# A change to a kernel

A Trainium2 kernel in raw Bass. Each change is traced through the code before it is run; then its result is given, and at the end why.

## The inputs

The reference program's inputs, by name, type and shape:

~~~text
x: float32 [8, 128, 512]
ctx_4096: float32 [8, 128, 512]
mask_BxSxS2_ff1: float32 [8, 128, 128]
L0_attn_Wq: float32 [512, 512]
L0_attn_bq: float32 [512]
L0_attn_Wk: float32 [512, 512]
L0_attn_bk: float32 [512]
L0_attn_Wv: float32 [512, 512]
L0_attn_bv: float32 [512]
L0_attn_Wo: float32 [512, 512]
L0_attn_bo: float32 [512]
L0_xattn_wq: float32 [512, 4096]
L0_xattn_wk: float32 [512, 1024]
L0_xattn_wv: float32 [512, 1024]
L0_xattn_wo: float32 [4096, 512]
L0_ffn_gate_qweight: int32 [64, 1376]
L0_ffn_gate_scales: float16 [4, 1376]
L0_ffn_gate_zeros: int32 [4, 172]
L0_ffn_up_qweight: int32 [64, 1376]
L0_ffn_up_scales: float16 [4, 1376]
L0_ffn_up_zeros: int32 [4, 172]
L0_ffn_down_qweight: int32 [172, 512]
L0_ffn_down_scales: float16 [11, 512]
L0_ffn_down_zeros: int32 [11, 64]
~~~

## The kernel

This version passes the check below. Parts that the changes do not touch are left out, as marked.

~~~python
from contextlib import ExitStack
import numpy as np
import concourse.bass as bass
from concourse import mybir
ALU = mybir.AluOpType
ACT = mybir.ActivationFunctionType
AX_X = mybir.AxisListType.X
F32 = mybir.dt.float32
F16 = mybir.dt.float16
BF16 = mybir.dt.bfloat16
I32 = mybir.dt.int32
U16 = mybir.dt.uint16
P = 128
NB, S, D = 8, 128, 512
# ... lines 15 to 18 left out
BH = HALF // S
# ... lines 20 to 22 left out
G, QH, DK = 8, 4, 128
INTER, GS, PACK = 1376, 128, 8
NI = -(-INTER // P)
# ... lines 26 to 32 left out
E_P = 8
# ... lines 34 to 37 left out
BLOCKS = NK * NHALF
TILES1 = 2 * BH
STEPS1 = BLOCKS * TILES1
FIRST = -TILES1 - 4
PAIRED = (0, 1), (G - 2, G - 1)
ORDER = ([(0, 0), (1, 0), (0, 1), (1, 1)] + [(g, h) for g in range(2, G - 2) for h in range(NHALF)]
         + [(G - 2, 0), (G - 1, 0), (G - 2, 1), (G - 1, 1)])
T0 = STEPS1 + 8
IDLE = 16
STEPS = len(ORDER) * BH
END = T0 + STEPS
def fill_plan():
# ... lines 50 to 52 left out
    plan += [(STEPS1 - 3 + h, "q", (0, h)) for h in range(QH)]
    plan += [(STEPS1 + 1, "k", (1,)), (STEPS1 + 2, "v", (1,))]
    plan += [(STEPS1 + 3, "q", (1, 0)), (STEPS1 + 4, "q", (1, 1)), (STEPS1 + 5, "q", (1, 2))]
    plan += [(STEPS1 + 6, "o", (4,)), (STEPS1 + 7, "o", (5,)), (STEPS1 + 7, "o", (6,))]
    plan += [(T0, "o", (7,)), (T0, "t", (0, 4))]
    plan += [(T0 + 1, "q", (1, 3)), (T0 + 1, "t", (0, 5)), (T0 + 1, "t", (0, 6)), (T0 + 2, "t", (0, 7))]
    for block in range(2, len(ORDER)):
        s = T0 + BH * (block - 1) - 1
        plan += [(s, "q", (block, 0)), (s, "k", (block,)), (s + 1, "q", (block, 1)), (s + 2, "q", (block, 2)),
                 (s + 3, "q", (block, 3)), (s + 3, "v", (block,))]
    plan += [(END - 5 + b, "t", (1, b)) for b in range(4)]
    plan.sort(key=lambda fill: fill[0])
    return plan
FILLS = fill_plan()
NF = len(FILLS)
ROPES = [f for f, (_, kind, _) in enumerate(FILLS) if kind in "qk"]
# ... lines 69 to 71 left out
def quiet(t):
    return all(FILLS[f][1] == "t" for f in fills_at(t))
def find_fill(kind, *what):
    return FILLS.index(next(f for f in FILLS if f[1] == kind and f[2] == what))
def ropes_before(f):
    return sum(1 for r in ROPES if r < f)
def first_fill(g):
    return min(f for f, (_, kind, what) in enumerate(FILLS) if kind in "kvq" and ORDER[what[0]][0] == g)
def last_fill(g):
    return max(f for f, (_, kind, what) in enumerate(FILLS) if kind in "kvq" and ORDER[what[0]][0] == g)
def last_merge(g):
    return BH * BLOCK_OF[(g, NHALF - 1)] + BH - 1
def weight_plan():
    qkv = {0: [39, 41, 42, 43, 44, 45], 1: [54, 55, 57, 58, 60, 61]}
    out = {0: [50, 52, 55, 58], 1: [T0 + 2, T0 + 3, T0 + 4, T0 + 5]}
    for g in range(2, G):
        s, room = FILLS[last_fill(g - 2)][0] + 1, FILLS[first_fill(g)][0] - FILLS[last_fill(g - 2)][0] - 1
        qkv[g] = [s + p for p in range(6)] if room >= 6 else [s, s, s + 1, s + 1, s + 2, s + 2]
        s = T0 + last_merge(g - 2) + 4
        out[g] = [s + h for h in range(QH)]
    return qkv, out
QKV_SLOT, OUT_SLOT = weight_plan()
W1_SLOT = {(3, 0): 7, (3, 1): 9, (3, 2): 10}
X_SLOT = {0: 5, 1: 7, 2: 10, 3: 12}
CTX_SLOT = {(1, 0): 9, (1, 1): 11, (1, 2): 15, (1, 3): 17, (0, 0): 25, (0, 1): 27, (0, 2): 31, (0, 3): 33}
# ... lines 97 to 103 stand in the diff
GATE_UP = ([(i, 0) for i in range(4)] + [(i, 1) for i in range(4)]
           + [(i, h) for i in range(4, NI) for h in range(NHALF)])
GU_POS = {ih: n for n, ih in enumerate(GATE_UP)}
# ... lines 107 to 112 stand in the diff
                   fq, fs, fz, stack_d, tables_d, ident_d, tri_d, cosq_d, sinq_d, cosk_d, sink_d, shq_d, shz_d, out):
    with ExitStack() as ctx:
        def sem(name):
            return ctx.enter_context(nc.semaphore(name))
        def sb(name, shape, dt, stack=ctx):
            return stack.enter_context(nc.sbuf_tensor(name, shape, dt))
        bank = [ctx.enter_context(nc.psum_tensor(f"bank{i}", [P, 512], F32)) for i in range(8)]
        res = sb("res", [P, NB, D], F32)
# ... lines 121 to 128 stand in the diff
        identb = sb("identb", [P, P], BF16)
        tri = sb("tri", [P, P], BF16)
        mbias = sb("mbias", [P, NB, S], BF16)
        bcol = sb("bcol", [P, 3, NK], F32)
        bcols = sb("bcols", [P, 3, NK], F32)
        cosq = sb("cosq", [P, S], F32)
        sinq = sb("sinq", [P, S], F32)
        cosk = sb("cosk", [P, S], F32)
        sink = sb("sink", [P, S], F32)
        shq = sb("shq", [P, 1], U16)
        shz = sb("shz", [P, PACK], I32)
        rden1 = sb("rden1", [P, 2, HC], F32)
        den2 = sb("den2", [P, 2, QH], F32)
        rden2 = sb("rden2", [P, 2, QH], F32)
        lnst = sb("lnst", [P, 2, 6], F32)
        lnmv = sb("lnmv", [P, 3, 2], F32)
        lnve, lnrs = sb("lnve", [P, 3, 1], F32), sb("lnrs", [P, 3, 1], F32)
        power = sb("power", [P, 1], F32)
        def at(kb, name, shape, dt):
            with ExitStack() as place:
                if kb:
                    sb(f"under_{name}", [P, int(kb * 512)], F16, place)
                return sb(name, shape, dt, place)
        qstk = at(0, "qstk", [P, 2, 4, HALF], F16)
        kstk = at(8, "kstk", [P, 2, 2, 4, HALF], F16)
        q1h, q1l = at(24, "q1h", [P, HALF], F16), at(25, "q1l", [P, HALF], F16)
        k1h, k1l = at(26, "k1h", [P, HALF], F16), at(27, "k1l", [P, HALF], F16)
        v1h = at(28, "v1h", [P, 2, BH, HC, HD1 + 1], F16)
        v1l = at(30.25, "v1l", [P, 2, BH, HC, HD1], F16)
        onrm = at(32.25, "onrm", [P, 2, P], F32)
        oTh, oTl = at(33.5, "oTh", [P, NK, T], F16), at(41.5, "oTl", [P, NK, T], F16)
        woTh, woTl = at(49.5, "woTh", [P, NK, D], F16), at(53.5, "woTl", [P, NK, D], F16)
        xs = [at(57.5, "xs0", [P, NK, HALF], F32), at(65.5, "xs1", [P, NK, HALF], F32)]
        w1s = [at(73.5, "w1s0", [P, 3, NK, P], F32), at(65.5, "w1s1", [P, 3, NK, P], F32)]
        w1h = [at(kb, f"w1h{c}", [P, 3, NK, P], F16) for c, kb in enumerate((79.5, 85.5, 155.5, 119.5))]
        w1l = [at(kb, f"w1l{c}", [P, 3, NK, P], F16) for c, kb in enumerate((82.5, 88.5, 158.5, 127.5))]
        qkf = at(91.5, "qkf", [P, 2, HALF], F32)
        woTs = at(95.5, "woTs", [P, NK, D], F32)
        mask_f = at(103.5, "mask_f", [P, NB, S], F32)
        bo_bc = at(107.5, "bo_bc", [P, D], F32)
        tri_f = at(109.5, "tri_f", [P, P], F32)
        tz, ts = at(110, "tz", [NR, D // PACK], I32), at(110.25, "ts", [NR, D], F16)
        znb = at(111.25, "znb", [NR, D], I32)
        z1, sw = at(113.25, "z1", [NR, D], F16), at(114.25, "sw", [NR, D], F16)
        cTh, cTl = at(139.5, "cTh", [P, NK, T], F16), at(147.5, "cTl", [P, NK, T], F16)
        xqs = at(57.5, "xqs", [P, NK, QH * DK], F32)
        xks, xvs = at(65.5, "xks", [P, NK, DK], F32), at(67.5, "xvs", [P, NK, DK], F32)
        xqh, xql = at(115.5, "xqh", [P, 2, NK, QH * DK], F16), at(123.5, "xql", [P, 2, NK, QH * DK], F16)
        xkh, xkl = at(131.5, "xkh", [P, 2, NK, DK], F16), at(133.5, "xkl", [P, 2, NK, DK], F16)
        xvh, xvl = at(135.5, "xvh", [P, 2, NK, DK], F16), at(137.5, "xvl", [P, 2, NK, DK], F16)
        rcos, rsin = at(79.5, "rcos", [P, 2, HALF], F32), at(83.5, "rsin", [P, 2, HALF], F32)
        rot = at(87.5, "rot", [P, 2, HALF], F32)
        q2h, q2l = at(0, "q2h", [P, 2, QH, HALF], F16), at(8, "q2l", [P, 2, QH, HALF], F16)
        k2h, k2l = at(91.5, "k2h", [P, 2, HALF], F16), at(93.5, "k2l", [P, 2, HALF], F16)
# ... lines 183 to 189 stand in the diff
        nib = at(42, "nib", [P, 3 * D], U16)
        dif = at(45, "dif", [P, 2, 3 * D], F16)
        deq = at(51, "deq", [P, 2, 3 * D], F32)
        wg_at = (63, 155.5, 99.5, 103.5)
        wgh = [at(kb, f"wgh{i}", [P, 2, D], F16) for i, kb in enumerate(wg_at)]
        wgl = [at(kb + 2, f"wgl{i}", [P, 2, D], F16) for i, kb in enumerate(wg_at)]
        wd_at = (67, 77.5, 159.5, 87.5, 89.5, 91.5, 93.5, 95.5, 97.5, 107.5, 109.5)
        wdh = [at(kb, f"wdh{i}", [P, D], F16) for i, kb in enumerate(wd_at)]
        wdl = [at(kb + 1, f"wdl{i}", [P, D], F16) for i, kb in enumerate(wd_at)]
        in_at = (115.5, 119.5, 123.5, 127.5, 131.5, 135.5, 139.5, 143.5, 147.5, 151.5, 0)
        inh = [at(kb, f"inh{i}", [P, T], F16) for i, kb in enumerate(in_at)]
        inl = [at(kb + 2, f"inl{i}", [P, T], F16) for i, kb in enumerate(in_at)]
        sig, gated = at(79.5, "sig", [P, 2, HALF], F32), at(83.5, "gated", [P, 2, HALF], F32)
        yh = at(4, "yh", [P, 2, D], F16)
        early_in, table_in, res_in, wo1_in, codes_tab_in = (
            sem("early_in"), sem("table_in"), sem("res_in"), sem("wo1_in"), sem("codes_tab_in"))
        w1_in, ctx_in, x_in = sem("w1_in"), [sem("ctx_in0"), sem("ctx_in1")], [sem(f"x_in{k}") for k in range(NK)]
        x_late, w1_first, bias_in = sem("x_late"), [sem(f"w1_first{i}") for i in range(6)], sem("bias_in")
        first_hi, first_lo, idle_zero, idle_done = sem("first_hi"), sem("first_lo"), sem("idle_zero"), sem("idle_done")
        xT_hi, xT_lo, cT_hi, cT_lo = sem("xT_hi"), sem("xT_lo"), sem("cT_hi"), sem("cT_lo")
        consts_ready, mask_ready, res_ready, zeroed, power_set = (
            sem("consts_ready"), sem("mask_ready"), sem("res_ready"), sem("zeroed"), sem("power_set"))
        scaled_bias, wo1_hi, wo1_ready = sem("scaled_bias"), sem("wo1_hi"), sem("wo1_ready")
        w1_hi, w1_lo = sem("w1_hi"), sem("w1_lo")
        piece_scaled, piece_hi = sem("piece_scaled"), sem("piece_hi")
        k1_psum, q1_psum, v1_psum = sem("k1_psum"), sem("q1_psum"), sem("v1_psum")
        k1_f32, q1_f32, v1_hi, v1_lo = sem("k1_f32"), sem("q1_f32"), sem("v1_hi"), sem("v1_lo")
        qk_hi, qk_lo = sem("qk_hi"), sem("qk_lo")
        k1_out, q1_out, stack_in = sem("k1_out"), sem("q1_out"), [sem("stack_in0"), sem("stack_in1")]
        s_psum, nmax_done, ebias_done, exp_done = sem("s_psum"), sem("nmax_done"), sem("ebias_done"), sem("exp_done")
        t_psum, pT_hi, pT_lo = sem("t_psum"), sem("pT_hi"), sem("pT_lo")
        pv_done, rden_done, onrm_done, oT_psum = sem("pv_done"), sem("rden_done"), sem("onrm_done"), sem("oT_psum")
        oT_hi, oT_lo = sem("oT_hi"), sem("oT_lo")
        ln_sum, ln_stat, ln_aggr, ln_ve, ln_rs, ln_out = (
            sem("ln_sum"), sem("ln_stat"), sem("ln_aggr"), sem("ln_ve"), sem("ln_rs"), sem("ln_out"))
        xt_hi, late_psum, late_hi, late_lo = sem("xt_hi"), sem("late_psum"), sem("late_hi"), sem("late_lo")
        xq_in, xkv_in, xo_in = sem("xq_in"), sem("xkv_in"), sem("xo_in")
        xq_hi, xq_lo, xo_hi, xo_lo = sem("xq_hi"), sem("xq_lo"), sem("xo_hi"), sem("xo_lo")
        fill_psum, fill_free, rope_rot, rope_hi, rope_lo = (
# ... lines 229 to 235 stand in the diff
            sem("f_nib"), sem("f_dif"), sem("f_deq"), sem("f_whi"), sem("f_wlo"), sem("f_dlo"))
        f_gate, f_up, f_sig, f_gated, f_inter, f_ihi, f_ilo = (
            sem("f_gate"), sem("f_up"), sem("f_sig"), sem("f_gated"), sem("f_inter"), sem("f_ihi"), sem("f_ilo"))
        f_y, f_y16, out_done = sem("f_y"), sem("f_y16"), sem("out_done")
        def split_products(pe, out_ap, ah, al, bh, bl, first, last):
            pe.matmul(out_ap, ah, bh, start=first, stop=False)
            pe.matmul(out_ap, ah, bl, start=False, stop=False)
            return pe.matmul(out_ap, al, bh, start=False, stop=last)
        def rope_out(f):
            _, kind, what = FILLS[f]
            if kind == "k":
# ... lines 247 to 253 left out
        def proj_bank(j, which):
            return bank[(3 * j + "kqv".index(which)) % 2]
        def turn_bank(u):
            return bank[4 + 3 * (u % 2)]
# ... lines 258 to 261 left out
        def _(sp):
# ... lines 263 to 276 left out
            def bring_keys(j):
# ... lines 278 to 280 left out
                for slot, part in enumerate((0, 1, 0)):
                    for side in range(2):
                        rows = slice(slot * ROWS + side * HD1, slot * ROWS + (side + 1) * HD1)
                        sp.dma_start(kstk[rows, j % 2, side, :, :],
                                     stack_d[j % 2, part].rearrange("(p s d) t -> s d p t", s=2, d=HD1)[side]
                                     ).then_inc(stack_in[j % 2], 16)
            def stack_rows(j):
# ... lines 288 to 290 left out
                    sp.wait_ge(s_psum, TILES1 * (j - 1))
                bring_keys(j)
                sp.wait_ge(q1_out, 32 * (j + 1))
# ... lines 294 to 305 stand in the diff
                    sp.dma_start(dst[:, :, :], w.rearrange("(k p) n -> p k n", p=P)[:, :, g * DK:(g + 1) * DK]).then_inc(xkv_in, 16)
            def load_o(g):
                if g == 0:
                    sp.wait_ge(wo1_ready, NK)
                    sp.wait_ge(mask_ready, 1)
                    sp.wait_ge(res_ready, NB)
# ... lines 312 to 317 stand in the diff
                if i >= 2:
                    sp.wait_ge(f_deq, i - 1)
                sp.dma_start(qst[:, i % 2, :].rearrange("p (m n) -> p m n", m=3),
                             fq[i].rearrange("m p n -> p m n")).then_inc(codes_in[i % 2], 16)
                sp.dma_start(tst[:, i % 2, :, :],
                             tables_d[:, 3 * i:3 * i + 3, :].rearrange("t m n -> t (m n)").partition_broadcast(P)).then_inc(codes_in[i % 2], 16)
# ... lines 324 to 336 left out
            for dst, src in ((ident, ident_d), (tri_f, tri_d)):
# ... lines 338 to 358 left out
            stack_rows(3)
            sp.dma_start(woTs[:, :, :], woT.rearrange("(k p) n -> p k n", p=P)).then_inc(wo1_in, 16)
            sp.wait_ge(tab_ready, 2)
# ... lines 362 to 381 stand in the diff
                sp.dma_start(out[b], res[:, b, :]).then_inc(out_done, 16)
# ... lines 383 to 389 stand in the diff
            nc.gpsimd.tensor_copy(identb[:, :], ident[:, :]).then_inc(consts_ready, 1)
            nc.gpsimd.tensor_copy(tri[:, :], tri_f[:, :]).then_inc(consts_ready, 1)
# ... lines 392 to 430 left out
            def pieces(t):
                for (c, i), slot in W1_SLOT.items():
                    if slot == t:
                        w1_piece(c, i)
                for g in POOL_QKV:
                    for piece in range(6):
                        if QKV_SLOT[g][piece] == t:
                            qkv_piece(g, piece)
                for g in POOL_OUT:
                    for h in range(QH):
                        if OUT_SLOT[g][h] == t:
# ... lines 442 to 448 left out
            def rotated_lo(f):
                r = ropes_before(f)
                hi, lo = rope_out(f)
                pool.wait_ge(rope_hi, r + 1)
# ... lines 453 to 461 stand in the diff
            def scale_codes(i):
                pool.wait_ge(f_dif, i + 1)
# ... lines 464 to 474 left out
            def inverse_sds(layer, t):
                for (norm, b), slot in APPLY_SLOT.items():
                    if norm == layer and slot == t + 1:
                        inverse_sd(layer * NB + b)
            for t in range(FIRST, END + 7):
                j, n, v = t // TILES1, t % TILES1, t - T0
# ... lines 481 to 491 left out
                if 0 <= v < STEPS:
# ... lines 493 to 496 left out
                for i in CODES_SLOT:
                    if CODES_SLOT[i] == t:
                        scale_codes(i)
                inverse_sds(0, t)
            for i in range(len(CODES_SLOT), NI):
# ... lines 502 to 505 left out
        def _(act):
            def split_hi(dst, src, e):
                return nc.scalar.activation(dst, src, ACT.Copy, scale=2.0 ** e)
            def w1_split_hi(c, i):
# ... lines 510 to 513 left out
                split_hi(w1h[c][:, i, :, :], w1s[c % 2][:, i, :, :], E_W).then_inc(w1_hi, 1)
# ... lines 515 to 535 left out
            def v1_out(j):
                act.wait_ge(v1_psum, j + 1)
                if j >= 2:
                    act.wait_ge(pv_done, TILES1 * (j - 1))
# ... lines 540 to 542 left out
            def exps1(u):
# ... lines 544 to 546 left out
                split_hi(ebias[:, u % 2, :], nmax[:, u % 2, :], -2 * E_QK - 2).then_inc(ebias_done, 1)
# ... lines 548 to 550 left out
                for j in range(4):
                    last = nc.scalar.activation(prob[:, u % 2, j * S:(j + 1) * S],
                                                bank[2 + u % 2][:, j * S:(j + 1) * S], ACT.Exp,
                                                bias=ebias[:, u % 2, j:j + 1], scale=2.0 ** (-2 * E_QK) / 4)
                last.then_inc(exp_done, 1)
            def p1_hi(u):
                act.wait_ge(t_psum, u + 1)
                if u >= 2:
# ... lines 559 to 565 stand in the diff
                if piece == 4:
                    act.wait_ge(xkv_in, 32 * (g + 1))
                if g == 1:
# ... lines 569 to 573 left out
                split_hi(dst, src, E_W).then_inc(xq_hi, 1)
            def o_weight_hi(g, h):
# ... lines 576 to 579 left out
                split_hi(xoh[:, g % 2, h, :], xos[:, h, :], E_W).then_inc(xo_hi, 1)
            def rotated_hi(f):
                r, n = ropes_before(f), FILLS[f][2][0]
                hi, _ = rope_out(f)
# ... lines 584 to 587 left out
            def values_hi(f):
                n = FILLS[f][2][0]
                act.wait_ge(fill_psum, f + 1)
                if n >= 2:
                    act.wait_ge(c_pv, BH * (n - 1))
                split_hi(v2h[:, n % 2, :, :], bank[f % 2][:, :].rearrange("p (b d) -> p b d", b=BH),
                         E_V2 - E_X - E_W).then_inc(v2_hi, 1)
            def turned_hi(f):
                b = FILLS[f][2][1]
                act.wait_ge(fill_psum, f + 1)
                split_hi(aTh[:, :, b * S:(b + 1) * S], by_k(bank[f % 2][:, :]), E_X).then_inc(xt_hi, 1)
            def late_turned_hi(b):
                act.wait_ge(late_psum, b - BH + 1)
                split_hi(aTh[:, :, b * S:(b + 1) * S], by_k(bank[4 + b % 2][:, :]), E_X).then_inc(late_hi, 1)
            def weight_pieces(t):
                for g in range(len(POOL_QKV), G):
                    for piece in range(6):
                        if QKV_SLOT[g][piece] == t:
                            qkv_hi(g, piece)
                for g in range(len(POOL_OUT), G):
                    for h in range(QH):
# ... lines 609 to 620 left out
            def x_split_hi(half, k):
                act.wait_ge(x_in[k] if half == 0 else x_late, 16)
                split_hi(aTh[:, k, half * HALF:(half + 1) * HALF], xs[0][:, k, :], E_X).then_inc(xT_hi, 1)
# ... lines 624 to 627 left out
            def bring_first_queries():
                act.wait_ge(q1_out, 32)
                for slot, part in enumerate((2, 2, 3)):
                    act.dma_start(qstk[slot * ROWS:(slot + 1) * ROWS, 0, :, :],
                                  stack_d[0, part].rearrange("(p r) t -> r p t", r=ROWS)).then_inc(stack_in[0], 16)
# ... lines 633 to 640 left out
            for i, e in enumerate((E_QK, E_QK, E_V1)):
                split_hi(bcols[:, i, :], bcol[:, i, :], e).then_inc(scaled_bias, 1)
            w1_split_hi(0, 2)
            for t in range(FIRST, T0):
                j, n = t // TILES1, t % TILES1
                rotations(t)
                if 0 <= t < STEPS1:
                    exps1(t)
                if 1 <= t <= STEPS1:
# ... lines 650 to 665 left out
                for k, slot in X_SLOT.items():
                    if slot == t:
                        x_split_hi(1, k)
                weight_pieces(t)
                bank_splits(t)
            def exps(v):
# ... lines 672 to 678 stand in the diff
                    last = nc.scalar.activation(prob[:, v % 2, j * S:(j + 1) * S],
                                                bank[2 + v % 2][:, j * S:(j + 1) * S], ACT.Exp,
                                                bias=ebias[:, v % 2, j:j + 1], scale=2.0 ** (-E_QK - E_Q2),
# ... lines 682 to 691 stand in the diff
                    act.wait_ge(c_wo, v - 1)
                split_hi(o2h[:, v % 2, :, :], bank[5][:, :].rearrange("p (h t) -> p h t", h=QH), -E_P).then_inc(c_o_hi, 1)
            def weights_hi(i):
                act.wait_ge(f_deq, i + 1)
                if i == 2:
                    act.wait_ge(xo_lo, QH * G)
# ... lines 698 to 704 left out
            def gate_sigmoid(n):
# ... lines 706 to 708 left out
                nc.scalar.activation(sig[:, n % 2, :], bank[2 * (n % 2)][:, :], ACT.Sigmoid,
                                     scale=2.0 ** (-E_X - E_W)).then_inc(f_sig, 1)
            def inter_hi(n):
                i, half = GATE_UP[n]
                act.wait_ge(f_inter, n + 1)
                nc.scalar.activation(inh[i][:, half * HALF:(half + 1) * HALF], gated[:, n % 2, :],
# ... lines 715 to 727 stand in the diff
                bank_splits(t)
                if t in LATE_TURN:
                    late_turned_hi(LATE_TURN[t])
# ... lines 731 to 737 left out
            for n in range(len(GU_USE), len(GATE_UP)):
                if n % 2 == 0 and n // 2 + 1 < NI and n >= 6:
# ... lines 740 to 743 left out
        def _(dve):
            def split_lo(dst, src, hi, e):
                return nc.vector.scalar_tensor_tensor(out=dst, in0=src, scalar=2.0 ** e, in1=hi,
                                                      op0=ALU.mult, op1=ALU.subtract)
            def w1_split_lo(c, i):
                dve.wait_ge(w1_hi, 3 * c + i + 1)
                split_lo(w1l[c][:, i, :, :], w1s[c % 2][:, i, :, :], w1h[c][:, i, :, :], E_W).then_inc(w1_lo, 1)
            def ctx_split(half, k):
# ... lines 752 to 755 left out
                split_lo(cTl[:, k, cols], xs[half][:, k, :], cTh[:, k, cols], E_X).then_inc(cT_lo, 1)
            def wo1_split(k):
# ... lines 758 to 760 left out
                split_lo(woTl[:, k, :], woTs[:, k, :], woTh[:, k, :], E_W).then_inc(wo1_ready, 1)
            def v1_split_lo(j):
                dve.wait_ge(v1_hi, j + 1)
                split_lo(v1l[:, j % 2, :, :, :].rearrange("p b h d -> p (b h) d"),
# ... lines 765 to 767 left out
            def row_max1(u):
# ... lines 769 to 771 left out
                nc.vector.tensor_reduce(nmax[:, u % 2, :], bank[2 + u % 2][:, :].rearrange("p (h k) -> p h k", h=4),
                                        AX_X, ALU.max, negate=True).then_inc(nmax_done, 1)
            def p1_lo(u):
# ... lines 775 to 781 stand in the diff
                    dve.wait_ge(oT_psum, w - 1)
                o = bank[5][:, 0:HC * (HD1 + 1)].rearrange("p (h d) -> p h d", h=HC)
                nc.vector.reciprocal(rden1[:, w % 2, :].unsqueeze(2), o[:, :, HD1:HD1 + 1]).then_inc(rden_done, 1)
# ... lines 785 to 788 left out
            def turned_out(j):
# ... lines 790 to 792 left out
                nc.vector.tensor_scalar(oTh[:, c, cols], bank[6][:, :], bias, None, ALU.add).then_inc(oT_hi, 1)
                dve.wait_ge(oT_hi, j + 1)
                nc.vector.scalar_tensor_tensor(out=oTl[:, c, cols], in0=bank[6][:, :], scalar=bias, in1=oTh[:, c, cols],
# ... lines 796 to 812 left out
            def add_self(f):
# ... lines 814 to 816 left out
                nc.vector.scalar_tensor_tensor(out=res[:, b, :], in0=bank[f % 2][:, :], scalar=2.0 ** (-E_V1 - E_W),
                                               in1=res[:, b, :], op0=ALU.mult, op1=ALU.add).then_inc(fill_free, 1)
            def turned_lo(f):
                layer, b = FILLS[f][2]
                dve.wait_ge(xt_hi, sum(1 for k in FILLS[:f + 1] if k[1] == "t"))
                split_lo(aTl[:, :, b * S:(b + 1) * S], by_k(bank[f % 2][:, :]), aTh[:, :, b * S:(b + 1) * S],
# ... lines 823 to 831 left out
            def rotation_parts(f):
# ... lines 833 to 838 left out
                for dst, src, to, table in ((rcos, every, every, cos), (rsin, hi, lo, sin), (rsin, lo, hi, sin)):
                    last = nc.vector.scalar_tensor_tensor(
# ... lines 841 to 843 left out
            def values_lo(f):
                n = FILLS[f][2][0]
                dve.wait_ge(v2_hi, n + 1)
                split_lo(v2l[:, n % 2, :, :], bank[f % 2][:, :].rearrange("p (b d) -> p b d", b=BH),
                         v2h[:, n % 2, :, :], E_V2 - E_X - E_W).then_inc(fill_free, 1)
            def consume(f):
                kind = FILLS[f][1]
                if kind in "kq":
                    rotation_parts(f)
                if kind == "v":
                    values_lo(f)
                if kind == "t":
                    turned_lo(f)
                if kind == "o":
                    add_self(f)
                    statistics(0, FILLS[f][2][0])
            def qkv_lo(g, piece):
# ... lines 861 to 864 left out
                split_lo(dst, src, hi, E_W).then_inc(xq_lo, 1)
            def o_weight_lo(g, h):
                dve.wait_ge(xo_hi, QH * (g - len(POOL_OUT)) + h + 1)
                split_lo(xol[:, g % 2, h, :], xos[:, h, :], xoh[:, g % 2, h, :], E_W).then_inc(xo_lo, 1)
            def weight_pieces(t):
                for g in range(len(POOL_QKV), G):
                    for piece in range(6):
                        if QKV_SLOT[g][piece] == t:
                            qkv_lo(g, piece)
                for g in range(len(POOL_OUT), G):
                    for h in range(QH):
                        if OUT_SLOT[g][h] == t:
                            o_weight_lo(g, h)
            def apply_norms(t):
                for (layer, b), slot in APPLY_SLOT.items():
                    if slot == t:
                        normalised(layer, b)
            def row_max(v):
# ... lines 883 to 885 left out
                nc.vector.tensor_reduce(nmax[:, v % 2, :], bank[2 + v % 2][:, :].rearrange("p (h k) -> p h k", h=QH),
                                        AX_X, ALU.max, negate=True).then_inc(c_nmax, 1)
            def row_sum_inverse(v):
                dve.wait_ge(c_exp, v + 1)
                if v >= 2:
# ... lines 891 to 900 stand in the diff
                    dve.wait_ge(c_wo, v - 1)
                split_lo(o2l[:, v % 2, :, :], bank[5][:, :].rearrange("p (h t) -> p h t", h=QH), o2h[:, v % 2, :, :],
                         -E_P).then_inc(c_o_lo, 1)
            def add_out(v):
# ... lines 905 to 908 left out
                nc.vector.scalar_tensor_tensor(out=r, in0=bank[6 + v % 2][:, :], scalar=2.0 ** (-E_V2 - E_W),
# ... lines 910 to 935 left out
            def gate_times_up(n):
# ... lines 937 to 939 left out
                nc.vector.tensor_tensor(gated[:, n % 2, :], bank[2 * (n % 2)][:, :], sig[:, n % 2, :],
# ... lines 941 to 955 left out
            def x_split_lo(half, k):
                cols = slice(half * HALF, (half + 1) * HALF)
                dve.wait_ge(xT_hi, half * NK + k + 1)
                split_lo(aTl[:, k, cols], xs[0][:, k, :], aTh[:, k, cols], E_X).then_inc(xT_lo, 1)
# ... lines 960 to 969 left out
            for t in range(FIRST, T0):
# ... lines 971 to 978 left out
                if 0 <= t < STEPS1:
                    row_max1(t)
                if 2 <= t <= STEPS1 + 1:
# ... lines 982 to 991 left out
                for k, slot in X_SLOT.items():
                    if slot == t - 1:
                        x_split_lo(1, k)
                for (half, k), slot in CTX_SLOT.items():
                    if slot == t:
                        ctx_split(half, k)
                for k, slot in WO1_SLOT.items():
                    if slot == t:
# ... lines 1000 to 1009 left out
            for t in range(T0, END + 7):
                v = t - T0
                if 4 <= v < STEPS + 4:
# ... lines 1013 to 1030 stand in the diff
                    consume(f)
                if t in LATE_TURN:
                    late_turned_lo(LATE_TURN[t])
                for i in CODES_SLOT:
                    if WEIGHTS_SLOT.get(i) == t:
                        weights_lo(i)
                    if CODES_SLOT[i] == t:
# ... lines 1038 to 1042 left out
            for n in range(len(GU_USE), len(GATE_UP)):
                if n % 2 == 0 and n // 2 + 1 < NI and n >= 6:
                    weights_lo(n // 2 + 1)
                gate_times_up(n)
                if n % 2 == 1 and 5 <= (n + 5) // 2 < NI:
                    codes((n + 5) // 2)
                inter_lo(n)
            def add_ffn(b):
                dve.wait_ge(f_y, b + 1)
                nc.vector.tensor_scalar(yh[:, b % 2, :], bank[4 + b % 4][:, :], 2.0 ** (-E_I - E_W), None,
# ... lines 1053 to 1060 left out
        def _(pe):
            pe_ = nc.tensor
            def project(dst, wh, wl, xh, xl, cols):
                for k in range(NK):
                    last = split_products(pe_, dst, wh[k], wl[k], xh[:, k, cols], xl[:, k, cols], k == 0, k == NK - 1)
                return last
            def project_rows(dst, xh, xl, wh, wl, t0):
                for k in range(NK):
                    last = split_products(pe_, dst, xh[:, k, t0:t0 + S], xl[:, k, t0:t0 + S], wh[k], wl[k],
                                          k == 0, k == NK - 1)
                return last
            def project_part(dst, wh, wl, cols, part, first=False):
                for k in (2 * part, 2 * part + 1):
# ... lines 1074 to 1090 left out
            def queries1(j, part):
# ... lines 1092 to 1096 left out
                last = project_part(proj_bank(j, "q")[:, :], w1h[c][:, 1, :, :], w1l[c][:, 1, :, :], cols, part)
                if part == 1:
                    last.then_inc(q1_psum, 1)
            def values1(j, b):
# ... lines 1101 to 1104 left out
                last = project_rows(proj_bank(j, "v")[:, b * P:(b + 1) * P], aTh, aTl, [w1h[c][:, 2, k, :] for k in range(NK)],
                                    [w1l[c][:, 2, k, :] for k in range(NK)], half * HALF + b * S)
                if b == BH - 1:
                    last.then_inc(v1_psum, 1)
            def scores1(u):
                j, n = u // TILES1, u % TILES1
                t = slice(n // 2 * S, (n // 2 + 1) * S)
# ... lines 1112 to 1117 left out
                dst = bank[2 + u % 2][:, :].rearrange("p (h k) -> p h k", h=4)
                pe_.matmul(dst, identb[:, :], tri[:, :].unsqueeze(1).to_broadcast([P, 4, S]), start=True, stop=False)
                for i in range(2):
                    pair = 2 * (n % 2) + i
                    last = pe_.matmul(dst[:, 2 * i:2 * i + 2, :], qstk[0:3 * ROWS, j % 2, pair, t],
                                      kstk[0:3 * ROWS, j % 2, :, pair, t], start=False, stop=(i == 1))
                last.then_inc(s_psum, 1)
            def turn1(u):
                pe.wait_ge(exp_done, u + 1)
                if u >= 2:
                    pe.wait_ge(pT_lo, u - 1)
                for j in range(4):
                    last = pe_.transpose(turn_bank(u)[:, j * S:(j + 1) * S], prob[:, u % 2, j * S:(j + 1) * S], ident[:, :])
                last.then_inc(t_psum, 1)
            def weigh1(u):
                j, n = u // TILES1, u % TILES1
                b = n // 2
                pe.wait_ge(pT_lo, u + 1)
                if n == 0:
                    pe.wait_ge(v1_lo, j + 1)
                if n % 2 == 0 and u >= 2:
                    pe.wait_ge(onrm_done, j * BH + b)
# ... lines 1140 to 1146 stand in the diff
                last.then_inc(pv_done, 1)
            def turn_out1(w):
                j, b = w // BH, w % BH
# ... lines 1150 to 1152 left out
                pe_.transpose(bank[6][:, b * S:(b + 1) * S], onrm[:, w % 2, :], ident[:, :]).then_inc(oT_psum, 1)
            def fill(f):
                _, kind, what = FILLS[f]
                dst = bank[f % 2]
# ... lines 1157 to 1162 left out
                if kind in "kvq":
# ... lines 1164 to 1167 left out
                    if kind == "k" and n == 0:
                        pe.wait_ge(cT_lo, NHALF * NK)
                if kind == "q":
# ... lines 1171 to 1174 left out
                elif kind == "k":
                    last = project(dst[:, :], [xkh[:, i, k, :] for k in range(NK)], [xkl[:, i, k, :] for k in range(NK)],
                                   cTh, cTl, cols)
                elif kind == "v":
                    for b in range(BH):
                        last = project_rows(dst[:, b * P:(b + 1) * P], cTh, cTl, [xvh[:, i, k, :] for k in range(NK)],
                                            [xvl[:, i, k, :] for k in range(NK)], cols.start + b * S)
                elif kind == "o":
# ... lines 1183 to 1186 left out
                    for k in range(NK):
                        last = split_products(pe_, dst[:, :], oTh[:, k, b * S:(b + 1) * S], oTl[:, k, b * S:(b + 1) * S],
                                              woTh[:, k, :], woTl[:, k, :], k == 0, k == NK - 1)
                else:
                    layer, b = what
                    pe.wait_ge(ln_out, layer * NB + b + 1)
                    for k in range(NK):
                        last = pe_.transpose(dst[:, k * P:(k + 1) * P], res[:, b, k * P:(k + 1) * P], ident[:, :])
                last.then_inc(fill_psum, 1)
            def late_turn(b):
                pe.wait_ge(ln_out, NB + b + 1)
# ... lines 1198 to 1204 stand in the diff
                    last = pe_.transpose(bank[4 + b % 2][:, k * P:(k + 1) * P], res[:, b, k * P:(k + 1) * P], ident[:, :])
                last.then_inc(late_psum, 1)
            def scores(v):
                n = v // BH
                b, t = batch_of(v), slice(v % BH * S, (v % BH + 1) * S)
# ... lines 1210 to 1213 left out
                if v < 2:
                    pe.wait_ge(exp_done, STEPS1 - 1 + v)
                else:
                    pe.wait_ge(c_exp, v - 1)
                full = bank[2 + v % 2]
                pe_.matmul(full[:, :].rearrange("p (h k) -> p h k", h=QH), identb[:, :],
                           mbias[:, b, :].unsqueeze(1).to_broadcast([P, QH, S]), start=True, stop=False)
                for h in range(QH):
                    dst = full[:, h * S:(h + 1) * S]
                    pe_.matmul(dst, q2h[:, n % 2, h, t], k2h[:, n % 2, t], start=False, stop=False)
# ... lines 1224 to 1249 stand in the diff
                if v % BH == 0:
                    pe.wait_ge(xo_lo, 4 * (g + 1))
                if v >= 2:
# ... lines 1253 to 1255 left out
                for h in range(QH):
                    last = split_products(pe_, bank[6 + v % 2][:, :], o2h[:, v % 2, h, :], o2l[:, v % 2, h, :],
                                          xoh[:, g % 2, h, :], xol[:, g % 2, h, :], h == 0, h == QH - 1)
                last.then_inc(c_wo, 1)
            def gate_up(n):
# ... lines 1261 to 1265 left out
                if n == 1:
                    pe.wait_ge(c_exp, STEPS)
# ... lines 1268 to 1271 left out
                for m, done in ((0, f_gate), (1, f_up)):
                    project(bank[2 * (n % 2) + m][:, :], [wgh[i % 4][:, m, k * P:(k + 1) * P] for k in range(NK)],
                            [wgl[i % 4][:, m, k * P:(k + 1) * P] for k in range(NK)], aTh, aTl, cols).then_inc(done, 1)
            def down(b):
                pe.wait_ge(f_ilo, GU_POS[(NI - 1, b // BH)] + 1)
                if b == 0:
                    pe.wait_ge(f_dlo, NI)
# ... lines 1279 to 1281 left out
                for k in range(NI):
                    last = split_products(pe_, bank[4 + b % 4][:, :], inh[k][:, b * S:(b + 1) * S], inl[k][:, b * S:(b + 1) * S],
                                          wdh[k][:, :], wdl[k][:, :], k == 0, k == NI - 1)
# ... lines 1285 to 1291 stand in the diff
                if 0 <= t < STEPS1:
                    scores1(t)
                if j + 2 < BLOCKS and n in (4, 5):
# ... lines 1295 to 1301 left out
                if 3 <= t <= STEPS1 + 2:
                    weigh1(t - 3)
                if 1 <= t <= STEPS1:
                    turn1(t - 1)
                if 6 <= t <= STEPS1 + 4 and t % 2 == 0:
# ... lines 1307 to 1309 left out
            for t in range(T0, END + 7):
                v = t - T0
                if v < STEPS:
# ... lines 1313 to 1320 stand in the diff
                    fill(f)
                if 3 <= v <= STEPS + 2:
# ... lines 1323 to 1331 left out
def constants():
    ar = np.arange
    inv = (1.0 / np.float32(10000.0) ** (ar(0, DK, 2, dtype=np.float32) / np.float32(DK))).astype(np.float32)
    ang = (ar(S, dtype=np.float32)[None, :] * inv[:, None]).astype(np.float32)
# ... lines 1336 to 1339 left out
    part = ar(P)
    return {
        "ident": np.eye(P, dtype=np.float32),
        "tri": np.where(part[None, :] > part[:, None], np.float32(NEG), np.float32(0)).astype(np.float32),
        "cosq": cos * root, "sinq": sin * root, "cosk": cos, "sink": sin,
        "shq": (4 * (part % 4)).astype(np.uint16)[:, None],
        "shz": np.tile((4 * ar(PACK)).astype(np.int32)[None, :], (P, 1)),
    }
def layout(inputs):
    a = {k: np.asarray(v) for k, v in inputs.items()}
# ... lines 1350 to 1361 left out
    def k_tiles(v, n):
        return wide(v, NI * n).reshape(NK, -1, NI, n).transpose(2, 1, 0, 3).reshape(NI, -1, NK * n)
# ... lines 1364 to 1395 left out
~~~

## The check

Each version is built for the chip and then run in the instruction-level simulator with its race detector on. The run must end, and the outputs must be finite and agree with the reference within bounds. A version can fail by a data race, a semaphore race, a deadlock, NaN or inf, wrong values, a read of memory that it has not written, or a refusal by the build. The simulator fills memory that was never written with NaN and refuses most reads of bytes that still belong to an earlier tile.

## Change 1, to the kernel above

~~~diff
--- before.py
+++ after.py
@@ -97,7 +97,6 @@
 WO1_SLOT = {0: 35, 1: 39, 2: 41, 3: 43}
 TABLE_SLOT, MASK_SLOT, BIAS_SLOT = 19, 23, 17
 POOL_QKV, POOL_OUT = (0,), (0,)
-LOADS = sorted([(QKV_SLOT[g - 1][3], "qkv", g) for g in range(2, G)] + [(OUT_SLOT[g - 1][3], "o", g) for g in range(2, G)])
 APPLY_SLOT = {(0, b): FILLS[find_fill("o", b)][0] + 1 for b in range(NB)}
 APPLY_SLOT.update({(1, b): T0 + BH * (BLOCK_OF[(G - 1, b // BH)]) + b % BH + 5 for b in range(NB)})
 LATE_TURN = {APPLY_SLOT[(1, b)] + 1: b for b in range(BH, NB)}
@@ -107,6 +106,8 @@
 EARLY_GU = {END - 1: [0], END + 1: [1], END + 3: [2], END + 5: [3]}
 CODES_SLOT = {0: T0 + 48, 1: T0 + 50, 2: T0 + 53, 3: T0 + 57, 4: T0 + 62}
 WEIGHTS_SLOT = {0: T0 + 50, 1: T0 + 52, 2: T0 + 56, 3: T0 + 61}
+LOAD_CODES = {0: T0 + 4, 1: T0 + 6}
+LOAD_CODES.update({i + 2: slot + 1 for i, slot in CODES_SLOT.items() if slot < T0 + 60})
 GU_USE = {0: END, 1: END + 2, 2: END + 4, 3: END + 6}
 LAST_TILE = {b: max(v for v in range(STEPS) if ORDER[v // BH][1] * BH + v % BH == b) for b in range(NB)}
 def decoder_kernel(nc, x, xT, ctxT, mask, wqT, wkT, wvT, woT, bq, bk, bv, bo, xwq, xwk, xwv, xwo,
@@ -121,8 +122,7 @@
         aTh = sb("aTh", [P, NK, T], F16)
         aTl = sb("aTl", [P, NK, T], F16)
         prob = sb("prob", [P, 2, 512], F32)
-        pTh = sb("pTh", [P, 2, 512], F16)
-        pTl = sb("pTl", [P, 2, 512], F16)
+        pT = sb("pT", [P, 2, 2, 512], F16)
         nmax = sb("nmax", [P, 2, 4], F32)
         ebias = sb("ebias", [P, 2, 4], F32)
         ident = sb("ident", [P, P], F32)
@@ -183,7 +183,7 @@
         v2h, v2l = at(95.5, "v2h", [P, 2, BH, DK], F16), at(97.5, "v2l", [P, 2, BH, DK], F16)
         xos = at(99.5, "xos", [P, QH, D], F32)
         xoh, xol = at(107.5, "xoh", [P, 2, QH, D], F16), at(69.5, "xol", [P, 2, QH, D], F16)
-        pnrm = at(16, "pnrm", [P, 2, 512], F32)
+        pn = at(16, "pn", [P, 2, 2, 512], F16)
         o2h, o2l = at(20, "o2h", [P, 2, QH, S], F16), at(22, "o2l", [P, 2, QH, S], F16)
         qst = at(24, "qst", [P, 2, 3 * D], U16)
         tst = at(30, "tst", [P, 2, 2, 3 * D], F16)
@@ -229,7 +229,8 @@
             sem("fill_psum"), sem("fill_free"), sem("rope_rot"), sem("rope_hi"), sem("rope_lo"))
         v2_hi = sem("v2_hi")
         c_s, c_nmax, c_ebias, c_exp = sem("c_s"), sem("c_nmax"), sem("c_ebias"), sem("c_exp")
-        c_rden, c_pnrm, c_t, c_pT_hi, c_pT_lo = sem("c_rden"), sem("c_pnrm"), sem("c_t"), sem("c_pT_hi"), sem("c_pT_lo")
+        c_rden, c_pnrm, c_pn_hi, c_pn_lo = sem("c_rden"), sem("c_pnrm"), sem("c_pn_hi"), sem("c_pn_lo")
+        c_pT_in = [sem("c_pT_in0"), sem("c_pT_in1")]
         c_pv, c_o_hi, c_o_lo, c_wo, c_acc = sem("c_pv"), sem("c_o_hi"), sem("c_o_lo"), sem("c_wo"), sem("c_acc")
         tab_step, tab_ready, tab_out, codes_in = sem("tab_step"), sem("tab_ready"), sem("tab_out"), [sem("codes_in0"), sem("codes_in1")]
         f_nib, f_dif, f_deq, f_whi, f_wlo, f_dlo = (
@@ -294,12 +295,13 @@
                 for slot, part in enumerate((2, 2, 3)):
                     sp.dma_start(qstk[slot * ROWS:(slot + 1) * ROWS, j % 2, :, :],
                                  stack_d[j % 2, part].rearrange("(p r) t -> r p t", r=ROWS)).then_inc(stack_in[j % 2], 16)
-            def load_qkv(g):
+            def load_q(g):
                 if g == 0:
                     sp.wait_ge(cT_lo, NHALF * NK)
                 else:
                     sp.wait_ge(xq_lo, 6 * (g - 1) + 4)
                 sp.dma_start(xqs[:, :, :], xwq.rearrange("(k p) n -> p k n", p=P)[:, :, g * QH * DK:(g + 1) * QH * DK]).then_inc(xq_in, 16)
+            def load_kv(g):
                 if g >= 1:
                     sp.wait_ge(xq_lo, 6 * g)
                 for dst, w in ((xks, xwk), (xvs, xwv)):
@@ -312,6 +314,14 @@
                 else:
                     sp.wait_ge(xo_lo, 4 * g)
                 sp.dma_start(xos[:, :, :], xwo.rearrange("(h p) n -> p h n", p=P)[:, g * QH:(g + 1) * QH, :]).then_inc(xo_in, 16)
+            def turn_probabilities(v):
+                sp.wait_ge(c_pn_lo, v + 1)
+                if v >= 2:
+                    sp.wait_ge(c_pv, v - 1)
+                else:
+                    sp.wait_ge(pv_done, STEPS1)
+                sp.dma_start_transpose(pT[:, v % 2, :, :].rearrange("p c (h q) -> p (c h) q", q=S),
+                                       pn[:, v % 2, :, :].rearrange("p c k -> p (c k)")).then_inc(c_pT_in[v % 2], 16)
             def load_codes(i):
                 if i == 0:
                     sp.wait_ge(fill_free, find_fill("o", NB - 1) + 1)
@@ -362,20 +372,30 @@
             for t, src in enumerate((z1, sw)):
                 sp.dma_start(tables_d[t], src[:, :]).then_inc(tab_out, 16)
             stack_rows(4)
-            load_qkv(0)
+            load_q(0)
+            load_kv(0)
             stack_rows(5)
             stack_rows(6)
             sp.wait_ge(tab_out, 32)
             load_o(0)
             stack_rows(7)
-            load_qkv(1)
+            load_q(1)
+            load_kv(1)
             load_o(1)
-            for _, kind, g in LOADS:
-                if kind == "qkv":
-                    load_qkv(g)
-                else:
-                    load_o(g)
-            for i in range(NI):
+            for t in range(STEPS1, END + 1):
+                if 1 <= t - T0:
+                    turn_probabilities(t - T0 - 1)
+                for g in range(2, G):
+                    if QKV_SLOT[g - 1][3] + 1 == t:
+                        load_q(g)
+                    if QKV_SLOT[g - 1][5] + 1 == t:
+                        load_kv(g)
+                    if OUT_SLOT[g - 1][3] + 1 == t:
+                        load_o(g)
+                for i, slot in LOAD_CODES.items():
+                    if slot == t:
+                        load_codes(i)
+            for i in range(len(LOAD_CODES), NI):
                 load_codes(i)
             for b in range(NB):
                 sp.wait_ge(ln_out, 2 * NB + b + 1)
@@ -383,7 +403,7 @@
             sp.wait_ge(out_done, 16 * NB)
         @block.gpsimd
         def _(pool):
-            nc.gpsimd.memset(pTh[:, 0, :], 0.0).then_inc(idle_zero, 1)
+            nc.gpsimd.memset(pT[:, 0, 0, :], 0.0).then_inc(idle_zero, 1)
             nc.gpsimd.memset(power[:, :], -0.5).then_inc(power_set, 1)
             pool.wait_ge(power_set, 1)
             pool.wait_ge(early_in, 32)
@@ -453,9 +473,7 @@
                 nc.gpsimd.tensor_tensor(lo, rot[:, r % 2, :], hi, ALU.subtract).then_inc(rope_lo, 1)
             def p_norm(v):
                 pool.wait_ge(c_rden, v + 1)
-                if v >= 2:
-                    pool.wait_ge(c_t, v - 1)
-                nc.gpsimd.tensor_tensor(pnrm[:, v % 2, :].rearrange("p (h k) -> p h k", h=QH),
+                nc.gpsimd.tensor_tensor(prob[:, v % 2, :].rearrange("p (h k) -> p h k", h=QH),
                                         prob[:, v % 2, :].rearrange("p (h k) -> p h k", h=QH),
                                         rden2[:, v % 2, :].unsqueeze(2).to_broadcast([P, QH, S]),
                                         ALU.mult).then_inc(c_pnrm, 1)
@@ -559,7 +577,7 @@
                     act.wait_ge(pv_done, u - 1)
                 else:
                     act.wait_ge(idle_done, 1)
-                split_hi(pTh[:, u % 2, :], turn_bank(u)[:, :], E_P).then_inc(pT_hi, 1)
+                split_hi(pT[:, u % 2, 0, :], turn_bank(u)[:, :], E_P).then_inc(pT_hi, 1)
             def qkv_hi(g, piece):
                 if piece == 0:
                     act.wait_ge(xq_in, 16 * (g + 1))
@@ -672,7 +690,7 @@
                 act.wait_ge(c_nmax, v + 1)
                 if v >= 2:
                     act.wait_ge(c_exp, v - 1)
-                    act.wait_ge(c_pnrm, v - 1)
+                    act.wait_ge(c_pn_lo, v - 1)
                 split_hi(ebias[:, v % 2, :], nmax[:, v % 2, :], -E_QK - E_Q2).then_inc(c_ebias, 1)
                 act.wait_ge(c_ebias, v + 1)
                 for j in range(QH):
@@ -682,10 +700,10 @@
                                                 accum_out=den2[:, v % 2, j:j + 1])
                 last.then_inc(c_exp, 1)
             def p_hi(v):
-                act.wait_ge(c_t, v + 1)
+                act.wait_ge(c_pnrm, v + 1)
                 if v >= 2:
-                    act.wait_ge(c_pv, v - 1)
-                split_hi(pTh[:, v % 2, :], bank[4][:, :], E_P).then_inc(c_pT_hi, 1)
+                    act.wait_ge(c_pT_in[v % 2], 16 * (v // 2))
+                split_hi(pn[:, v % 2, 0, :], prob[:, v % 2, :], E_P).then_inc(c_pn_hi, 1)
             def o_hi(v):
                 act.wait_ge(c_pv, v + 1)
                 if v >= 2:
@@ -715,13 +733,11 @@
                                      ACT.Copy).then_inc(f_ihi, 1)
             for t in range(T0, END + 7):
                 v = t - T0
+                if 1 <= v <= STEPS:
+                    p_hi(v - 1)
                 rotations(t)
                 weight_pieces(t)
-                if v < STEPS and not quiet(t):
-                    exps(v)
-                if 1 <= v <= STEPS:
-                    p_hi(v - 1)
-                if v < STEPS and quiet(t):
+                if v < STEPS:
                     exps(v)
                 if 2 <= v <= STEPS + 1:
                     o_hi(v - 2)
@@ -775,7 +791,7 @@
                 dve.wait_ge(pT_hi, u + 1)
                 if u >= 2:
                     dve.wait_ge(pv_done, u - 1)
-                split_lo(pTl[:, u % 2, :], turn_bank(u)[:, :], pTh[:, u % 2, :], E_P).then_inc(pT_lo, 1)
+                split_lo(pT[:, u % 2, 1, :], turn_bank(u)[:, :], pT[:, u % 2, 0, :], E_P).then_inc(pT_lo, 1)
             def normalise(w):
                 dve.wait_ge(pv_done, 2 * w + 2)
                 if w >= 2:
@@ -891,10 +907,8 @@
                     dve.wait_ge(c_pnrm, v - 1)
                 nc.vector.reciprocal(rden2[:, v % 2, :], den2[:, v % 2, :]).then_inc(c_rden, 1)
             def p_lo(v):
-                dve.wait_ge(c_pT_hi, v + 1)
-                if v >= 2:
-                    dve.wait_ge(c_pv, v - 1)
-                split_lo(pTl[:, v % 2, :], bank[4][:, :], pTh[:, v % 2, :], E_P).then_inc(c_pT_lo, 1)
+                dve.wait_ge(c_pn_hi, v + 1)
+                split_lo(pn[:, v % 2, 1, :], prob[:, v % 2, :], pn[:, v % 2, 0, :], E_P).then_inc(c_pn_lo, 1)
             def o_lo(v):
                 dve.wait_ge(c_o_hi, v + 1)
                 if v >= 2:
@@ -1013,18 +1027,16 @@
                     add_out(v - 4)
                     if LAST_TILE[batch_of(v - 4)] == v - 4:
                         statistics(1, batch_of(v - 4))
+                if 1 <= v <= STEPS:
+                    p_lo(v - 1)
                 if v < STEPS:
                     row_max(v)
                 weight_pieces(t - 1)
                 apply_norms(t)
-                if 1 <= v <= STEPS and quiet(t):
-                    p_lo(v - 1)
                 if v < STEPS:
                     row_sum_inverse(v)
                 for f in fills_at(t)[:1]:
                     consume(f)
-                if 1 <= v <= STEPS and not quiet(t):
-                    p_lo(v - 1)
                 if 2 <= v <= STEPS + 1:
                     o_lo(v - 2)
                 for f in fills_at(t)[1:]:
@@ -1140,7 +1152,7 @@
                 for i in range(4):
                     h = 2 * (2 * (n % 2) + i // 2) + i % 2
                     dst = bank[5][:, h * (HD1 + 1):(h + 1) * (HD1 + 1)]
-                    ph, pl = (t[:, u % 2, i * S:(i + 1) * S] for t in (pTh, pTl))
+                    ph, pl = (pT[:, u % 2, part, i * S:(i + 1) * S] for part in range(2))
                     pe_.matmul(dst, ph, v1h[:, j % 2, b, h, :], start=True, stop=False)
                     pe_.matmul(dst[:, 0:HD1], ph, v1l[:, j % 2, b, h, :], start=False, stop=False)
                     last = pe_.matmul(dst, pl, v1h[:, j % 2, b, h, :], start=False, stop=True)
@@ -1198,7 +1210,7 @@
                 if b >= BH + 2:
                     pe.wait_ge(late_lo, b - BH - 1)
                 elif b == BH:
-                    pe.wait_ge(c_pT_lo, STEPS)
+                    pe.wait_ge(pT_lo, STEPS1)
                 else:
                     pe.wait_ge(c_o_lo, STEPS)
                 for k in range(NK):
@@ -1224,26 +1236,17 @@
                     pe_.matmul(dst, q2h[:, n % 2, h, t], k2l[:, n % 2, t], start=False, stop=False)
                     last = pe_.matmul(dst, q2l[:, n % 2, h, t], k2h[:, n % 2, t], start=False, stop=(h == QH - 1))
                 last.then_inc(c_s, 1)
-            def turn(v):
-                pe.wait_ge(c_pnrm, v + 1)
-                if v >= 1:
-                    pe.wait_ge(c_pT_lo, v)
-                else:
-                    pe.wait_ge(pT_lo, STEPS1)
-                for h in range(QH):
-                    last = pe_.transpose(bank[4][:, h * S:(h + 1) * S], pnrm[:, v % 2, h * S:(h + 1) * S], ident[:, :])
-                last.then_inc(c_t, 1)
             def weigh(v):
                 n = v // BH
-                pe.wait_ge(c_pT_lo, v + 1)
+                pe.wait_ge(c_pT_in[v % 2], 16 * (v // 2 + 1))
                 if v % BH == 0:
                     pe.wait_ge(fill_free, find_fill("v", n) + 1)
                 if v >= 1:
                     pe.wait_ge(c_o_lo, v)
                 else:
                     pe.wait_ge(onrm_done, BLOCKS * BH)
-                split_products(pe_, bank[5][:, :], v2h[:, n % 2, v % BH, :], v2l[:, n % 2, v % BH, :], pTh[:, v % 2, :],
-                               pTl[:, v % 2, :], True, True).then_inc(c_pv, 1)
+                split_products(pe_, bank[5][:, :], v2h[:, n % 2, v % BH, :], v2l[:, n % 2, v % BH, :], pT[:, v % 2, 0, :],
+                               pT[:, v % 2, 1, :], True, True).then_inc(c_pv, 1)
             def merge(v):
                 g = ORDER[v // BH][0]
                 pe.wait_ge(c_o_lo, v + 1)
@@ -1285,7 +1288,7 @@
                 last.then_inc(f_y, 1)
             pe.wait_ge(idle_zero, 1)
             for i in range(IDLE):
-                last = pe_.matmul(bank[7][:, :], pTh[:, 0, 0:P], pTh[:, 0, :], start=True, stop=True)
+                last = pe_.matmul(bank[7][:, :], pT[:, 0, 0, 0:P], pT[:, 0, 0, :], start=True, stop=True)
             last.then_inc(idle_done, 1)
             for t in range(FIRST, T0):
                 j, n = t // TILES1, t % TILES1
@@ -1313,8 +1316,6 @@
                     scores(v)
                 for f in fills_at(t)[:1]:
                     fill(f)
-                if 1 <= v <= STEPS:
-                    turn(v - 1)
                 if 2 <= v <= STEPS + 1:
                     weigh(v - 2)
                 for f in fills_at(t)[1:]:
~~~

### Trace

1. Hunks in order.
- Constants: `LOADS` is removed and `LOAD_CODES` is added.
- Buffers: `pTh`/`pTl` become `pT [P,2,2,512] F16`. `pnrm` F32 becomes `pn [P,2,2,512] F16` at 16 KiB.
- Semaphores: `c_t`, `c_pT_hi`, `c_pT_lo` go; `c_pn_hi`, `c_pn_lo`, `c_pT_in[2]` come.
- SP: `load_qkv` splits into `load_q` and `load_kv`. New `turn_probabilities` is a DMA transpose from `pn` to `pT`. The `LOADS` loop becomes a loop over `t`.
- Pool: the memset targets `pT[:,0,0,:]`; `p_norm` works in place on `prob` without the `c_t` wait.
- ACT: `p1_hi` writes `pT`; `exps` waits on `c_pn_lo`; `p_hi` reads `prob`, writes `pn`, and moves to the front of the step.
- - DVE: `p1_lo` writes `pT`; `p_lo` waits on `c_pn_hi`, reads `prob`, writes `pn`, and moves earlier.
- - PE: `turn` is removed; `weigh1`, `weigh`, `late_turn` and the idle matmuls read `pT` or are given other waits.

2. Space. `pT` is 2·2·512·2 = 4096 bytes, equal to `pTh` plus `pTl`. `pn` is 4096 bytes, equal to the old `pnrm`, so it spans 16 to 20 KiB and `o2h` still starts at 20. Nothing grows.

3. Does `pn` overwrite live `kstk` (8 to 24 KiB)? `p_hi(0)` waits `c_pnrm >= 1`, which follows `c_rden`, `c_exp`, `c_nmax` and `c_s` from `scores(0)`. PE issues `scores(0)` after every `scores1`, and the Trainium skill's TensorE page says matmuls complete in program order. The overlay is closed by that chain.

4. The transpose operands. The source is `pn[:, v%2]` viewed `[128, 1024]`; the destination is `pT[:, v%2]` viewed `[128, 8, 128]`. The dtype is 2-byte, the issuer is SP, the destination is SBUF, and 128 partitions is a multiple of 16. This meets the Trainium skill's DMA page on X-bar constraints. Column c·512 + h·128 + k goes to partition k, block (c, h), query q, which is the layout `weigh` reads. No other transposing stream appears in the printed lines.

5. Slots of `c_pT_in`. v=0: `weigh(0)` waits slot 0 at 16. v=2: `p_hi(2)` waits 16·1 before rewriting `pn[:,0]`, and the DMA waits `c_pv >= 1`, so `weigh(0)` has read `pT[:,0]`. `weigh(2)` waits 32. v=63: slot 1 waits 16·32 = 512, from 32 transfers. Only one transfer per slot is in flight. For v below 2, `pv_done >= STEPS1` protects `pT` from `weigh1`.

6. `prob` in place. `p_norm(v)` follows `c_exp` through `c_rden`; `p_hi` follows `c_pnrm`; `p_lo` follows `c_pn_hi`; `exps(v+2)` waits `c_pn_lo >= v+1`. The chain covers every reader.

7. Removed waits with `turn`: `pT_lo, STEPS1` before bank 4. Bank 4 is next written by `late_turn(BH)`, which now waits `pT_lo, STEPS1`. Bank 7 goes to `merge(1)`; PE has already waited `pT_lo, u+1` in `weigh1(STEPS1-1)`. Both banks are ordered.

8. The SP loop: `for t in range(STEPS1, END + 1)`. Constants: HALF = 512, since `qkf` spans 4 KiB; BH = 4, TILES1 = 8, NK = 4, NHALF = 2, so BLOCKS = 8, STEPS1 = 64, T0 = 72, STEPS = 64, END = 136. `turn_probabilities` runs for t = 73 to 136, v = 0 to 63, complete.

9. Does each load's trigger fall inside 64 to 136? `weight_plan` prints `1: [54, 55, 57, 58, 60, 61]`. For g=2, `QKV_SLOT[g - 1][3] + 1 == t` needs t = 58 + 1 = 59, and `QKV_SLOT[g - 1][5] + 1 == t` needs t = 62. Both lie below the loop's first value, 64. The equality is never met, so neither `load_q(2)` nor `load_kv(2)` is issued. The old `LOADS` list sorted the entries and issued all of them, with no lower bound.

10. Could another line bring group 2? The printed prologue calls `load_q(0)`, `load_kv(0)`, `load_q(1)`, `load_kv(1)`. The names `load_q` and `load_kv` are new in this diff, so no untouched left-out line calls them.

11. Other triggers. For g=3, block 2 starts its fills at 72+4−1 = 75 and its "v" fill is at 78, so `last_fill(0)` is at step 78. `first_fill(2)` belongs to block 4 at 72+12−1 = 83. Room is 83−78−1 = 4, so `QKV_SLOT[2]` = [79,79,80,80,81,81]. `load_q(3)` triggers at 81 and `load_kv(3)` at 82, both in range. `load_o(2)` triggers at T0+5+1 = 78, in range.

12. Following the missing loads. ACT at t=79 runs `p_hi(6)`, then `weight_pieces(79)`, where `qkv_hi(2, 0)` executes `act.wait_ge(xq_in, 16 * (g + 1))`, that is 48. `load_q(0)` and `load_q(1)` have given 32. The next increment would be `load_q(3)` at SP step 81, which first needs `xq_lo >= 6*2+4` = 16, while groups 0 and 1 supply 12. Further `xq_lo` increments need `xq_hi` from `qkv_hi(2, …)`, the stopped instruction.

13. SP stops even earlier: at t=80 `turn_probabilities(7)` waits `c_pn_lo >= 8`, which needs `p_hi(7)` from ACT step 80. ACT never leaves step 79. `weigh(7)` on PE then waits for a transpose that is never issued, and DVE stops at `p_lo(7)`. No engine can raise `xq_in`.

14. `LOAD_CODES`, briefly: keys 0, 1, then 2 to 5 from `CODES_SLOT` 0 to 3 at T0+49, 51, 54, 58. The fifth slot, T0+62, is filtered out, so the tail loop resumes at 6. The count holds, though those steps lie after the stop.

15. Weighing. The new transposed path is ordered and legally shaped by the lines traced. The certain fault is that the group 2 query, key and value loads fall outside the loop's range, so ACT waits for 48 on a semaphore that stays at 32 on every schedule. The forecast is a hang around step 79. A build refusal of the transpose is a minor alternative.

Verdict before the run: it deadlocks (chance of passing: 3 in 100).

### Result

The version deadlocked.

~~~text
DeadlockException: Deadlock detected!
simulate(): machine quiescent with 6 timeline(s) still parked — deadlock:
  Core 0: DVE waits for ACT, ACT waits for SP, SP waits for DVE.
  Core 0: DVE is stuck at I-4798 (EventSemaphore, just before kernel.py:908): c_exp (Sem192) is 7 and must be >= 8. ACT I-2456 (Activation, kernel.py:697) would add 1, but comes 8 instructions after I-2444, where ACT is stuck; 56 more instructions would add to it.
  Core 0: ACT is stuck at I-2444 (EventSemaphore, just before kernel.py:526): xq_in (Sem176) is 32 and must be >= 48. SP I-292 (DMACopy, kernel.py:303) would add 16, but comes 4 instructions after I-286, where SP is stuck; 4 more instructions would add to it.
  Core 0: SP is stuck at I-286 (EventSemaphore, just before kernel.py:323): c_pn_lo (Sem196) is 7 and must be >= 8. DVE I-4816 (TensorScalarPtr, kernel.py:762) would add 1, but comes 13 instructions after I-4798, where DVE is stuck; 56 more instructions would add to it.
  Core 0: PL is stuck at I-827 (TensorTensor, kernel.py:476): c_rden (Sem193) is 7 and must be >= 8. DVE I-4799 (Reciprocal, kernel.py:908) would add 1, but comes 1 instruction after I-4798, where DVE is stuck; 56 more instructions would add to it.
  Core 0: PE is stuck at I-9441 (EventSemaphore, just before kernel.py:242): fill_free (Sem184) is 34 and must be >= 35. DVE I-4804 (TensorScalarPtr, kernel.py:856) would add 1, but comes 5 instructions after I-4798, where DVE is stuck; 81 more instructions would add to it.
~~~

## Trying a fix

Step 9 found this fault: ACT's `xq_in` is 32 and must be >= 48 because `load_q(2)` is skipped. Starting the loop at `QKV_SLOT[1][3] + 1`, step 59, recovers it and `load_kv(2)` at 62; every other printed trigger falls inside the range.

~~~diff
--- before.py
+++ after.py
@@ -383,5 +383,5 @@
             load_kv(1)
             load_o(1)
-            for t in range(STEPS1, END + 1):
+            for t in range(QKV_SLOT[1][3] + 1, END + 1):
                 if 1 <= t - T0:
                     turn_probabilities(t - T0 - 1)
~~~

`load_q(2)` and `load_kv(2)` wait for `xq_lo` at 10 and 12, which groups 0 and 1 supply without further SP work, so `xq_in` reaches 48 before ACT step 79. The other triggers keep their steps, and transposes still begin at 73. No space changes. The main risk is a fault hidden after step 80, for instance among the interleaved `load_codes` calls or in the transposed values. Chance of passing: 84 in 100.

The patched version passed the check.

The run confirms that issuing group 2's loads at steps 59 and 62 removes the deadlock, and that no fault hidden behind it fails the check; a chip did not run it. The patch cures the fault with one changed line. It gives up no part of the change and adds no wait. The printed triggers show no other place to mend.

## Why change 1 failed

The rule comes from the code: a wait must have enough increments ahead of it. The deleted sorted `LOADS` list kept it, because it issued every entry in order whatever its step, so a trigger below `STEPS1` cost nothing. A chip would hang too (not run); the Trainium skill's page on debugging hangs names unsatisfiable semaphore waits as a cause.

The trace in hindsight. The forecast was right. Step 9 decided it, and steps 12 and 13 bear out the cycle.

Step 13 is false twice. "DVE stops at `p_lo(7)`": the message has DVE at `c_exp` 7 of 8, which is `row_sum_inverse(7)` in t = 79, one step before `p_lo(7)`. "`weigh(7)` on PE then waits for a transpose": PE is parked on `fill_free` 34 of 35, likely inside `fill`, while `weigh(7)` belongs to t = 81. The cycle itself stands. In step 14, "those steps lie after the stop" fits keys 2 to 5 alone: keys 0 and 1, at T0+4 and T0+6, are steps 76 and 78, before SP's stop at step 80.

Step 8 derived HALF from the `qkf` placement because its line is left out. The pass of the patched version shows that the transpose and its ordering, which steps 3 to 7 trace, meet the check in the simulator.

To carry over. When a list that issues every entry is replaced by a loop that matches entries on equality with a step, compute the smallest and largest trigger from the plan and check that both lie within the loop's range, or that other code issues the entries outside it, as the tail loop over `load_codes` does here.
